# Macaron block: routed experts, windowed attention with sinks, routed experts again

A Trainium2 kernel in raw Bass, and a series of changes to it. Each change is traced through the code, then its result is given.

The kernel routes 8 batches of 512 tokens to 16 experts, runs the experts in pairs, applies attention with a window and 4 sink keys, and then runs a second routed expert phase. Each engine has its own instruction stream inside one block, stepping over batches or expert pairs with a loop whose first and last turns are unrolled. Semaphores such as `r_diff`, `a_var` and `a_xn` carry the order between engines, and `Bank.take` makes the tensor engine wait until the last reader of a PSUM bank is done. Inside the vector engine, `link` raises `vec_chain` and waits for the new count, and each loop turn must raise it by a fixed number. Routing results are scattered to DRAM slots by GPSIMD, four DMAs of 16 counts per group.

## The inputs

The reference program's inputs, by name, type and shape:

~~~text
L0_attn_x: float32 [8, 512, 128]
L0_attn_Wq: float32 [128, 128]
L0_attn_Wk: float32 [128, 64]
L0_attn_Wv: float32 [128, 64]
L0_attn_Wo: float32 [128, 128]
L0_attn_head_scales: float32 [8]
L0_attn_head_dirs: float32 [8, 3]
L0_ffn_gate_w: float32 [16, 128]
L0_ffn_w1: float32 [16, 128, 512]
L0_ffn_w2: float32 [16, 512, 128]
~~~

## The kernel

This version passes the check below. Parts that the changes do not touch are left out, as marked.

~~~python
from contextlib import ExitStack
import numpy as np
import concourse.bass as bass
from concourse import mybir
F32 = mybir.dt.float32
BF16 = mybir.dt.bfloat16
I32 = mybir.dt.int32
ALU = mybir.AluOpType
ACT = mybir.ActivationFunctionType
X = mybir.AxisListType.X
P = 128
B, T, D = 8, 512, 128
TOKENS = B * T
TILES = TOKENS // P
TB = T // P
H, KV, HD = 8, 4, 16
G = H // KV
SINKS = 4
E, FF = 16, 512
CAP = 320
PAIRS = E // 2
HALF = P // 2
PC = 2 * CAP // P
FC = FF // P
ROW = D + 4
MEAN, RSTD, WEIGHT, TOKEN = D, D + 1, D + 2, D + 3
NOWHERE = 8000.0
EPS = 1e-5
SCALE = 0.25
MASKED = -1e30
Q_PARTS = (0, 0, 0, 1, 1, 2)
K_PARTS = (1, 0, 2, 0, 1, 0)
NP = len(Q_PARTS)
KR = NP * HD
MR = KV * 3
DG = KV * HD
def constants():
    p = np.arange(P)
    q = np.arange(P)
    f, cols = {}, {}
    def add(name, a):
        a = np.ascontiguousarray(a, np.float32).reshape(P, -1)
        f[name] = a
        cols[name] = a.shape[1]
# ... lines 45 to 61 left out
    def addh(name, a):
        h[name] = np.ascontiguousarray(a, np.float32).reshape(P, -1)
        hc[name] = h[name].shape[1]
# ... lines 65 to 88 left out
class Count:
    def __init__(self, sem):
        self.sem, self.base, self.local, self.turn = sem, 0, 0, None
    def enter(self, turn, per):
        self.base, self.local, self.turn, self.per = self.value(), 0, turn, per
    def leave(self, turns):
        assert self.local == self.per, (self.sem, self.local, self.per)
        self.base, self.local, self.turn = self.base + turns * self.per, 0, None
    def value(self):
        at = self.base + self.local
        return at if self.turn is None else self.turn * self.per + at
    def up(self):
        self.local += 1
        return self.value()
class Bank:
    def __init__(self):
        self.last = None
    def take(self, eng, i, sem, reads, wait=lambda eng, s, value: eng.wait_ge(s, value)):
        if self.last is not None:
            s, value, at = self.last
            v = value(at if isinstance(at, int) == isinstance(i, int) else i - 1)
            if not isinstance(v, int) or v > 0:
                wait(eng, s, v)
        self.last = (sem, reads, i)
    def drain(self, eng, i):
        s, value, at = self.last
        eng.wait_ge(s, value(at if isinstance(at, int) else i - 1))
def macaron(nc, x, Wq, Wk, Wv, Wo, head_scales, head_dirs, gate_w, w1, w2, out):
    cf, at, ch, ath, kr_ones, fresh_rows = constants()
# ... lines 118 to 122 left out
    slots_d = [nc.dram_tensor(f"slots{i}", (E * CAP, ROW), F32, kind="Internal").ap() for i in range(2)]
    x1_d = nc.dram_tensor("x1", (TOKENS, D), F32, kind="Internal").ap()
# ... lines 125 to 132 left out
    with ctx:
        def sb(name, shape, dt=F32):
            return ctx.enter_context(nc.sbuf_tensor(name, shape, dt))
        def sem(name):
            return ctx.enter_context(nc.semaphore(name))
# ... lines 138 to 222 left out
        sc = [ctx.enter_context(nc.psum_tensor(f"sc{i}", [P, 2, 512], F32)) for i in range(2)]
        b4, b5, b6, b7 = (ctx.enter_context(nc.psum_tensor(f"b{i}", [P, 512], F32)) for i in (4, 5, 6, 7))
# ... lines 225 to 307 left out
        N_WEIGHTS = 7
        ST = TB - 1
        def wait(eng, s, value):
            if not isinstance(value, int) or value > 0:
                eng.wait_ge(s, value)
        def wait_apart(eng, s, value):
            if isinstance(value, int):
                return wait(eng, s, value)
            value = eng.to_reg(value)
            eng.wait_ge(tables_in, 48)
            eng.wait_ge(s, value)
        def has(i, n):
            return not isinstance(i, int) or 0 <= i < n
        def sweep(eng, step, start, lo, hi, stop, counts=()):
            for i in range(start, lo):
                step(i)
            with eng.Fori(lo, hi) as i:
                for c, per in counts:
                    c.enter(i - lo, per)
                step(i)
            for c, per in counts:
                c.leave(hi - lo)
            for i in range(hi, stop):
                step(i)
# ... lines 332 to 343 left out
        R_LO, R_HI = 2, B - 2
        E_LO, E_HI = 1, PAIRS - 1
        E2_LO, E2_HI = 2, PAIRS - 2
        A_LO, A_HI = 2, B - 3
        def tiles(n, k):
            return xall[:, bass.ds(n, k), :]
        block = ctx.enter_context(nc.Block())
        @block.sync
        def _(sp):
# ... lines 353 to 371 left out
            sp.dma_start(dirs[:].rearrange("p h c -> p (h c)"),
                         head_dirs.rearrange("h c -> (h c)").unsqueeze(0).to_broadcast([P, H * 3])).then_inc(weights_in, 16)
            sp.dma_start(hs4[:, :], head_scales.unsqueeze(0).to_broadcast([P, H])).then_inc(weights_in, 16)
            sp.dma_start(kT[KR:KR + MR].rearrange("r k t p -> r k (t p)"), ones_d).then_inc(weights_in, 16)
            def experts(phase):
# ... lines 377 to 421 left out
        def _(pe):
# ... lines 423 to 427 left out
            def r_turn(g, i, g_of):
                pe.wait_ge(r_xn, g + 1)
                bank4.take(pe, i, r_xnT, lambda i: g_of(i) + 1)
                for t in range(TB):
                    last = turn(b4[:, P * t:P * (t + 1)], xn[:, t, :], ident)
                last.then_inc(r_turned, 1)
            def r_logit(g, i, g_of):
                pe.wait_ge(r_xnT, g + 1)
                bank7.take(pe, i, r_diff, lambda i: g_of(i) + 1)
                for t in range(TB):
                    last = mm(b7[:, E * t:E * (t + 1)], xnT[:, t, :], gwT[:, :], start=(t == 0), stop=(t == TB - 1), skip_group_check=True)
                last.then_inc(r_logits, 1)
            def r_ranks(g, i, g_of):
                pe.wait_ge(r_onehot, g + 1)
                bank7.take(pe, i, r_based, lambda i: g_of(i) + 1)
                mm(b7[:, 0:TB * E], tab16["upto"], onehot[:].rearrange("p t e -> p (t e)"), start=True, stop=False, skip_group_check=True)
                for t in range(TB):
                    last = mm(b7[:, E * (t + 1):E * (TB + 1)].rearrange("p (t e) -> p t e", e=E), tab16["ones"],
                              onehot[:, t:t + 1, :].to_broadcast([P, TB - t, E]), start=False, stop=(t == TB - 1), skip_group_check=True)
                last.then_inc(r_rank, 1)
            def route_step(k, j, u):
                if has(k + 1, B):
                    r_turn(k + 1, k, lambda i: i + 1)
                if has(k, B):
                    r_ranks(k, k, lambda i: i)
                if has(k + 1, B):
                    r_logit(k + 1, k, lambda i: i + 1)
            sweep2(pe, route_step, -1, R_LO, R_HI, B)
            def experts(phase):
                g0 = PAIRS * phase
                def turn_in(p):
                    g = p + g0
                    pe.wait_ge(e_xn, g + 1)
                    wait(pe, e_rows, max(g - 2, g0) if isinstance(p, int) else g - 2)
                    for c in range(PC):
                        last = turn(b4[:, P * c:P * (c + 1)] if c < 4 else b5[:, 0:P], en[:, c, :], ident)
                    last.then_inc(e_turned, 1)
                def up(p, a):
                    g = p + g0
                    pe.wait_ge(w1_in[a], (g + 1) * 16)
                    if a == 0:
                        pe.wait_ge(e_xT, g + 1)
                    for f in range(FC):
                        wait(pe, e_gelu, (g * 2 + a - 1) * FC + f + 1)
                        mm(hid[f], w1s[a][:, P * f:P * (f + 1)], enT[:, :, HALF * a:HALF * (a + 1)],
                           start=True, stop=True).then_inc(e_hid, 1)
                def down(p, a):
                    g = p + g0
                    pe.wait_ge(w2_in[a], (g + 1) * 16)
                    wait(pe, e_yT[a], g)
                    for f in range(FC):
                        pe.wait_ge(e_gelu, (g * 2 + a) * FC + f + 1)
                        last = mm(yps[a], w2s[a][:, f, :], hT[a][:, f, :], start=(f == 0), stop=(f == FC - 1))
                    last.then_inc(e_yps[a], 1)
                def turn_back(p):
                    g = p + g0
                    for a in range(2):
                        pe.wait_ge(e_yT[a], g + 1)
                    if has(p + 2, PAIRS):
                        pe.wait_ge(e_xT, g + 3)
                    else:
                        pe.wait_ge(e_rows, g)
                    for c in range(PC):
                        last = turn(b4[:, P * c:P * (c + 1)] if c < 4 else b5[:, 0:P], yT[:, c, :], ident)
                    last.then_inc(e_back, 1)
                def step(p):
                    if has(p, PAIRS):
                        up(p, 0)
                    if has(p - 1, PAIRS):
                        down(p - 1, 1)
                    if has(p, PAIRS):
                        up(p, 1)
                    if has(p + 1, PAIRS):
                        turn_in(p + 1)
# ... lines 502 to 518 left out
            def a_turn(bb, b):
                pe.wait_ge(a_xn, bb + 1)
                bank6.take(pe, b, a_xnT, lambda b: b + 4)
                for t in range(TB):
                    last = turn(b6[:, P * t:P * (t + 1)], an[:, t, :], ident)
                last.then_inc(a_turned, 1)
            def a_project(bb, b, half):
                pe.wait_ge(a_xnT, bb + 1)
                bank6.take(pe, b, a_qkv_copied, lambda b: (b + 2) * 2 + half + 1)
                for u in range(2):
                    last = mm(b6[:, 2 * D * u:2 * D * (u + 1)], anT[:, 2 * half + u, :], wqkv[:, :],
                              start=(u == 0), stop=(u == 1), skip_group_check=True)
                last.then_inc(a_qkv, 1)
            def turn_q(n, t, bb, b, d):
                pe.wait_ge(a_stacked, bb * 2 + (t // 2 + 1))
                bank4.take(pe, b, q_copied, lambda b: b * TB + d + 1)
                for h in range(H):
                    last = turn(b4h[0:KR, P * h:P * (h + 1)], qs[:, t, h, :], identb)
                last.then_inc(q_turned, 1)
            def turn_k(n, t, b, d):
                bank4.take(pe, b, k_copied, lambda b: b * TB + d + 1)
                for j in range(KV):
                    last = turn(b4h[0:KR, P * j:P * (j + 1)], ks[:, t, j, :], identb)
                last.then_inc(k_turned, 1)
# ... lines 543 to 555 left out
            def sink_scores(t, b):
                bank7.take(pe, b, ps_diff, lambda b: b * ST + t)
                cols = b7[:, 0:H * SINKS].rearrange("p (h s) -> p h s", s=SINKS)
                if t == 1:
                    mm(cols, identb, tab16["sink1"].unsqueeze(1).to_broadcast([P, H, SINKS]), start=True, stop=False, skip_group_check=True)
                for h in range(H):
                    last = mm(cols[:, h, :], qT[0:KR, h // G, h % G, t, :], kT[0:KR, h // G, 0, 0:SINKS],
                              start=(t > 1 and h == 0), stop=(h == H - 1), skip_group_check=True)
                last.then_inc(sink_ready, 1)
            def turned_scores(n, t, h, more):
# ... lines 566 to 568 left out
                for jj in range(2):
                    j = 2 * h + jj
                    bank = sc[h][:, jj, :].rearrange("p (b g q) -> p b g q", b=2, g=G)
                    lo = 0 if t else 1
                    mm(bank[:, lo:], identb, tab16["turned_window"].rearrange("p (b q) -> p b q", b=2)[:, lo:].unsqueeze(2).to_broadcast([P, 2 - lo, G, P]),
                       start=True, stop=False, skip_group_check=True)
                    for kb in range(lo, 2):
                        last = mm(bank[:, kb], kT[:, j, t - 1 + kb, :], qT[:, j, :, t, :], start=False, stop=(kb == 1), skip_group_check=True)
                last.then_inc(st_ready, 1)
            def turn_max(n, b, d):
                pe.wait_ge(nm_split, n + 1)
                bank6.take(pe, b, nm_copied, lambda b: b * TB + d + 1)
                for g in range(G):
                    last = turn(b6h[KR:KR + MR, P * g:P * (g + 1)], nm3[:, g].rearrange("p k c -> p (k c)"), identb)
                last.then_inc(nm_turned, 1)
            def turn_sinks(t, bb, b):
                pe.wait_ge(ps_exp, bb * ST + t)
                bank6.take(pe, b, ps_copied, lambda b: b * ST + t if t < ST else b * ST)
                turn(b6[0:H * SINKS, 0:P], psk[t % 2][:, :], ident).then_inc(ps_turned, 1)
            def sink_values(b):
                bank7.take(pe, b, a_vsink, lambda b: b + 1, wait_apart)
                pe.wait_ge(v_copied, b * TB + 1)
                mm(b7[0:H * SINKS, 0:P], tab["repeat"][0:SINKS, :],
                   vaug[0:SINKS, 0, :, 0:P].rearrange("p j (u c) -> p u j c", u=2)[:, :, :, 0:HD], start=True, stop=True).then_inc(a_vs, 1)
            def values(n, t, h, bb):
# ... lines 594 to 596 left out
                pe.wait_ge(st_exp, n * 2 + h + 1)
                first = 0 if t else 1
                for j in (2 * h, 2 * h + 1):
                    for kb in range(first, 2):
                        last = mm(b5[:, 0:G * P], vcols[:, t - 1 + kb, P * j:P * (j + 1)], probs[t % 2][:, j, kb].rearrange("p g q -> p (g q)"),
                                  start=(j == 0 and kb == first), stop=(t == 0 and j == KV - 1), skip_group_check=True)
                if h == 1:
                    if t:
# ... lines 605 to 609 left out
            def turn_sums(n, b, d):
                pe.wait_ge(u_copied, n + 1)
                bank6.take(pe, b, o_normed, lambda b: b * TB + d + 1)
                for g in range(G):
                    last = turn(b6[:, P * g:P * (g + 1)], ou[:, g, :], ident)
                last.then_inc(u_turned, 1)
            def turn_out(n, b, d):
                pe.wait_ge(o_normed, n + 1)
                bank4.take(pe, b, o_copied, lambda b: b * TB + d + 1)
                turn(b4[:, 0:P], on[:, :], ident).then_inc(o_turned, 1)
            def project(n, b, d):
                pe.wait_ge(o_copied, n + 1)
                bank7.take(pe, b, x_added, lambda b: b * TB + d + 1)
                mm(b7[:, 0:D], oT[:, :], wo[:, :], start=True, stop=True).then_inc(wo_ready, 1)
            def step(b):
                for t in range(TB):
# ... lines 626 to 675 left out
        def _(act):
            act.wait_ge(gw_turned, 1)
            nc.scalar.copy(gwT[:, :], b6[:, 0:E]).then_inc(gw_copied, 1)
            def normalise(n0, dst, r, nb, which=range(TB)):
                for t in which:
                    ins = nc.scalar.activation(dst[:, t, :], tiles(n0 + t, 1).rearrange("p a d -> p (a d)"), ACT.Identity,
                                               scale=r[:, t:t + 1], bias=nb[:, t:t + 1])
                return ins
            def r_norm_wait(g):
                wait_apart(act, r_turned, g)
                wait_apart(act, r_shift, g + 1)
            def r_copy(g):
                act.wait_ge(r_turned, g + 1)
                wait(act, r_logits, g)
                nc.scalar.copy(xnT[:].rearrange("p t c -> p (t c)"), b4[:, :]).then_inc(r_xnT, 1)
            def r_exps(g):
                act.wait_ge(r_diff, g + 1)
                nc.scalar.activation(lexp[:].rearrange("p t e -> p (t e)"), ldiff[:].rearrange("p t e -> p (t e)"), ACT.Exp).then_inc(r_exp, 1)
            def route_step(k, j, u):
                if has(k + 1, B):
                    r_norm_wait(k + 1)
                    normalise((k + 1) * TB, xn, rstd[(u + 1) % 2], nbias).then_inc(r_xn, 1)
                    r_copy(k + 1)
                if has(k, B):
                    r_exps(k)
                    wait_apart(act, x_in[u], j * 16 + 16)
                    wait_apart(act, scattered[u], j * (16 * TB))
                    nc.scalar.copy(pay[u][:, :, 0:D], tiles(k * TB, TB)).then_inc(r_payx, 1)
            sweep2(act, route_step, -1, R_LO, R_HI, B)
            def experts(phase):
                g0 = PAIRS * phase
                nc.scalar.activation(ready[:, phase:phase + 1], tab["ident"][:, 0:1], ACT.Gelu_apprx_tanh)
                def gelus(p, a):
                    g = p + g0
                    wait(act, e_yps[a], g)
                    for f in range(FC):
                        act.wait_ge(e_hid, (g * 2 + a) * FC + f + 1)
                        nc.scalar.activation(hT[a][:, f, :], hid[f], ACT.Gelu_apprx_tanh).then_inc(e_gelu, 1)
                def y_copy(p, a):
                    g = p + g0
                    act.wait_ge(e_yps[a], g + 1)
                    wait(act, e_back, g)
                    nc.scalar.copy(yT[:, :, HALF * a:HALF * (a + 1)], yps[a].rearrange("p (c q) -> p c q", c=PC)).then_inc(e_yT[a], 1)
                def step(p):
                    if has(p, PAIRS):
                        gelus(p, 0)
                    if has(p - 1, PAIRS):
                        y_copy(p - 1, 1)
                    if has(p, PAIRS):
                        gelus(p, 1)
                        y_copy(p, 0)
                sweep(act, step, 0, E_LO, E_HI, PAIRS + 1)
            experts(0)
            def a_norm_wait(bb):
                wait_apart(act, a_turned, bb)
                wait_apart(act, a_shift, bb + 1)
            def qkv_copy(bb, half):
                act.wait_ge(a_qkv, bb * 2 + half + 1)
                wait(act, a_roped, bb * 2)
                ps = b6[:, :].rearrange("p (u h d) -> p u h d", u=2, d=HD)
                nc.scalar.copy(qkv[:, 2 * half:2 * half + 2], ps[:, :, 0:H + KV])
                nc.scalar.copy(vall[:, bass.ds(bb * TB + 2 * half, 2)].rearrange("p u k d -> p u (k d)"),
                               b6[:, :].rearrange("p (u c) -> p u c", u=2)[:, :, D + KV * HD:]).then_inc(a_qkv_copied, 1)
            def step(b):
                for t in range(TB):
# ... lines 741 to 755 left out
                    for h in range(2):
# ... lines 757 to 765 left out
                        if h == 0 and t == 2 and has(b + 3, B) and has(k, TILES):
                            a_norm_wait(b + 3)
                            normalise((b + 3) * TB, an, arstd, anbias, (0, 1))
                        if h == 0 and t == 3 and has(b - 1, B):
                            r_norm_wait(b - 1 + B)
# ... lines 771 to 777 left out
                        nc.scalar.copy(oT[:, :], b4[:, 0:P]).then_inc(o_copied, 1)
                    if t == 2 and has(b + 3, B):
                        if has(k, TILES):
                            ins = normalise((b + 3) * TB, an, arstd, anbias, (2, 3))
                        else:
                            a_norm_wait(b + 3)
                            ins = normalise((b + 3) * TB, an, arstd, anbias)
                        ins.then_inc(a_xn, 1)
                    if t == 3 and has(b - 1, B):
                        normalise((b - 1) * TB, xn, rstd[0], nbias, (2, 3)).then_inc(r_xn, 1)
                    if has(c, TILES):
                        act.wait_ge(nm_turned, c + 1)
                        nc.scalar.copy(qT[KR:KR + MR, :, :, tc, :].rearrange("r k g q -> r g k q"),
                                       b6h[KR:KR + MR, 0:G * P].rearrange("r (g q) -> r g q", g=G).unsqueeze(2).to_broadcast([MR, G, KV, P])).then_inc(nm_copied, 1)
                        if tc:
                            act.wait_ge(ps_diff, b * ST + tc)
                            wait(act, ps_turned, b * ST + tc - 2)
                            nc.scalar.activation(psk[tc % 2][:, :], psd[:].rearrange("p h s -> p (h s)"), ACT.Exp).then_inc(ps_exp, 1)
                    if t < 2 and has(b + 2, B):
                        qkv_copy(b + 2, t)
                    if t == 3 and has(b - 1, B):
                        r_copy(b - 1 + B)
                    if t == 3 and has(b + 3, B):
                        act.wait_ge(a_turned, b + 4)
                        wait(act, a_qkv, (b + 3) * 2)
                        nc.scalar.copy(anT[:].rearrange("p t c -> p (t c)"), b6[:, :]).then_inc(a_xnT, 1)
                    if t == 0 and has(b - 2, B):
                        wait_apart(act, scattered[0], (b - 2) * (16 * TB) + 16 * TB * 4)
                        nc.scalar.copy(pay[0][:, :, 0:D], tiles((b - 2) * TB, TB)).then_inc(r_payx, 1)
                        r_exps(b - 2 + B)
            sweep(act, step, -3, A_LO, A_HI, B + 2)
            experts(1)
        @block.vector
        def _(dve):
            v = nc.vector
            chain = Count(vec_chain)
            def link(ins, wait=wait):
                ins.then_inc(vec_chain, 1)
                wait(dve, vec_chain, chain.up())
            dve.wait_ge(tables_in, 48)
            def fresh_ranks():
                v.tensor_copy(base[:, :], tab["base"])
                link(v.tensor_copy(tok_now[:, :], tab["token"]))
            def means(n0, st, m, ve, done):
                for t in range(TB):
                    ins = v.bn_stats(st[:, t, :], tiles(n0 + t, 1).rearrange("p a d -> p (a d)"))
                link(ins, wait_apart)
                for t in range(TB):
                    ins = v.bn_aggr(m[:, t, :], st[:, t, :])
                link(ins)
                v.tensor_scalar(ve[:, :], m[:, :, 1], EPS, None, ALU.add).then_inc(done, 1)
            def shift(m, r, nb, done):
                v.scalar_tensor_tensor(nb[:, :], m[:, :, 0], -1.0, r[:, :], ALU.mult, ALU.mult).then_inc(done, 1)
            def r_shift_of(g, s):
                dve.wait_ge(r_rstd, g + 1)
                wait(dve, r_xn, g)
                shift(mv[s], rstd[s], nbias, r_shift)
            def r_route(g, s, before):
                logits = b7[:, 0:TB * E].rearrange("p (t e) -> p t e", e=E)
                dve.wait_ge(r_logits, g + 1)
                link(v.tensor_reduce(lmax[:, :], logits, X, ALU.max))
                v.tensor_tensor(ldiff[:], logits, lmax[:, :].unsqueeze(2).to_broadcast([P, TB, E]), ALU.subtract).then_inc(r_diff, 1)
                dve.wait_ge(r_diff, g + 1)
                link(v.scalar_tensor_tensor(cand[:], ldiff[:], 0.0, tab["descend"].unsqueeze(1).to_broadcast([P, TB, E]), ALU.is_equal, ALU.mult))
                link(v.tensor_reduce(first[:, :], cand[:], X, ALU.max))
                v.tensor_tensor(onehot[:], cand[:], first[:, :].unsqueeze(2).to_broadcast([P, TB, E]), ALU.is_equal).then_inc(r_onehot, 1)
                wait(dve, scattered[s], before)
                v.tensor_copy(pay[s][:, :, MEAN], mv[s][:, :, 0])
                v.tensor_copy(pay[s][:, :, RSTD], rstd[s][:, :])
                v.tensor_copy(pay[s][:, :, TOKEN], tok_now[:, :])
                v.tensor_scalar(tok_now[:, :], tok_now[:, :], float(T), None, ALU.add)
            def r_place(g, s):
                dve.wait_ge(r_rank, g + 1)
                link(v.tensor_tensor(place[:], b7[:, 0:TB * E].rearrange("p (t e) -> p t e", e=E),
                                     base[:, :].unsqueeze(1).to_broadcast([P, TB, E]), ALU.add))
                v.tensor_tensor(base[:, :], b7[:, TB * E:(TB + 1) * E], base[:, :], ALU.add).then_inc(r_based, 1)
                link(v.tensor_tensor(place[:], place[:], onehot[:], ALU.mult))
                v.tensor_scalar(limit[:, :], first[:, :], -float(CAP), float((E + 1) * CAP), ALU.mult, ALU.add)
                link(v.tensor_reduce(slot[:, :], place[:], X, ALU.add))
                dve.wait_ge(r_exp, g + 1)
                link(v.tensor_reduce(lsum[:, :], lexp[:], X, ALU.add))
                link(v.tensor_scalar(lsum[:, :], lsum[:, :], 2.0, None, ALU.mult))
                v.reciprocal(pay[s][:, :, WEIGHT], lsum[:, :])
                link(v.tensor_tensor(valid[:, :], slot[:, :], limit[:, :], ALU.is_lt))
                link(v.scalar_tensor_tensor(slot[:, :], slot[:, :], NOWHERE, valid[:, :], ALU.subtract, ALU.mult))
                v.tensor_scalar(slot_i[s][:, :], slot[:, :], NOWHERE, None, ALU.add).then_inc(r_slots, 1)
            def route_step(k, j, u):
                if has(k + 1, B):
                    r_shift_of(k + 1, (u + 1) % 2)
                if has(k, B):
                    r_route(k, u, j * (16 * TB))
                if has(k + 2, B):
                    dve.wait_ge(x_in[u], j * 16 + 32)
                    means((k + 2) * TB, stats, mv[u], veps, r_var)
                if has(k, B):
                    r_place(k, u)
            fresh_ranks()
            sweep2(dve, route_step, -2, R_LO, R_HI, B, [(chain, 2 * ROUTE_LINKS)])
            def experts(phase):
                g0 = PAIRS * phase
                def norm(p):
                    g = p + g0
                    dve.wait_ge(rows_in, (g + 1) * 16)
                    wait(dve, e_turned, g)
                    for c in range(PC):
                        r = rows[:, bass.ds(p, 1), c, :].rearrange("p a w -> p (a w)")
                        ins = v.tensor_scalar(en[:, c, :], r[:, 0:D], r[:, MEAN:MEAN + 1], r[:, RSTD:RSTD + 1], ALU.subtract, ALU.mult)
                    ins.then_inc(e_xn, 1)
                def copy_in(p):
                    g = p + g0
                    dve.wait_ge(e_turned, g + 1)
                    wait(dve, e_hid, g * (2 * FC))
                    v.tensor_copy(enT[:, 0:4, :].rearrange("p c q -> p (c q)"), b4[:, :])
                    v.tensor_copy(enT[:, 4, :], b5[:, 0:P]).then_inc(e_xT, 1)
                def add_back(p, u, before):
                    g = p + g0
                    wait(dve, e_scattered[u], before * (16 * PC))
                    r = rows[:, bass.ds(p, 1)].rearrange("p a c w -> p (a c) w")
                    v.tensor_copy(ytok[u][:, :], r[:, :, TOKEN])
                    dve.wait_ge(e_back, g + 1)
                    for c in range(PC):
                        ins = v.scalar_tensor_tensor(yrow[u][:, c, :], b4[:, P * c:P * (c + 1)] if c < 4 else b5[:, 0:P],
                                                     r[:, c, WEIGHT:WEIGHT + 1], r[:, c, 0:D], ALU.mult, ALU.add)
                    ins.then_inc(e_rows, 1)
                def step(p, j, u):
                    if has(p + 1, PAIRS):
                        norm(p + 1)
                        copy_in(p + 1)
                    if has(p - 1, PAIRS):
                        add_back(p - 1, (u + 1) % 2, j + (u - 1) + g0 // 2)
                sweep2(dve, step, -1, E2_LO, E2_HI, PAIRS + 1)
            experts(0)
            dve.wait_ge(weights_in, 16 * N_WEIGHTS)
            v.tensor_scalar(wqkv[:, 0:D], wqkv[:, 0:D], SCALE, None, ALU.mult)
            v.tensor_scalar(hs4[:, :], hs4[:, :], 1.0 / SCALE, None, ALU.mult).then_inc(weights_scaled, 1)
            dve.wait_ge(weights_scaled, 1)
            fresh_ranks()
            def maxima(n, t, b):
                for h in range(2):
                    wait_apart(dve, s_ready, n * 2 + h + 1)
                    lo = 0 if t else P
                    for i in range(H // 2):
                        ins = v.tensor_tensor_reduce(junk[:, H // 2 * h + i, lo:], sc[h][:, i // G, 2 * P * (i % G) + lo:2 * P * (i % G + 1)], tab16["window"][:, lo:],
                                                     scale=1.0, scalar=MASKED, op0=ALU.add, op1=ALU.max, accum_out=mx[:, H // 2 * h + i:H // 2 * h + i + 1])
                    ins.then_inc(s_maxed, 1)
                sinks = b7[:, 0:H * SINKS].rearrange("p (h s) -> p h s", s=SINKS)
                if t:
                    dve.wait_ge(sink_ready, b * ST + t)
                    link(v.tensor_reduce(nsink[:, :], sinks, X, ALU.max, negate=True))
                    link(v.scalar_tensor_tensor(nm[:, :], mx[:, :], -1.0, nsink[:, :], ALU.mult, ALU.min))
                else:
                    dve.wait_ge(s_maxed, n * 2 + 2)
                    link(v.tensor_scalar(nm[:, :], mx[:, :], -1.0, None, ALU.mult))
                wait(dve, nm_turned, n)
                m3 = nm3[:].rearrange("p g k c -> p k g c")
                mg = nm[:, :].rearrange("p (k g) -> p k g", g=G)
                rg = nrest[:, :].rearrange("p (k g) -> p k g", g=G)
                link(v.tensor_copy(m3[:, :, :, 0], mg))
                link(v.tensor_tensor(rg, mg, m3[:, :, :, 0], ALU.subtract))
                link(v.tensor_copy(m3[:, :, :, 1], rg))
                v.tensor_tensor(m3[:, :, :, 2], rg, m3[:, :, :, 1], ALU.subtract).then_inc(nm_split, 1)
                if t:
                    wait(dve, ps_exp, b * ST + t - 1)
                    v.tensor_tensor(psd[:], sinks, nm[:, :].unsqueeze(2).to_broadcast([P, H, SINKS]), ALU.add).then_inc(ps_diff, 1)
            def bend(bb):
                dve.wait_ge(a_roped, bb * 2 + 2)
                q3 = roped[:, :, 0:H, 0:3]
                d4 = dirs[:].unsqueeze(1).to_broadcast([P, TB, H, 3])
                link(v.tensor_tensor(dprod[:], q3, d4, ALU.mult))
                link(v.tensor_reduce(dsum[:], dprod[:], X, ALU.add))
                link(v.tensor_tensor(dscaled[:], dsum[:], hs4[:, :].unsqueeze(1).to_broadcast([P, TB, H]), ALU.mult))
                link(v.tensor_tensor(dprod[:], dscaled[:].unsqueeze(3).to_broadcast([P, TB, H, 3]), d4, ALU.mult))
                link(v.tensor_tensor(q3, q3, dprod[:], ALU.add))
                link(v.tensor_copy(part1[:], roped[:]))
                v.tensor_tensor(rest[:], roped[:], part1[:], ALU.subtract).then_inc(a_bent, 1)
            q5 = qs[:].rearrange("p t h (s d) -> p t h s d", s=NP)
            k5 = ks[:].rearrange("p t h (s d) -> p t h s d", s=NP)
            def stack(bb, half):
                if half == 0:
                    dve.wait_ge(a_bent, bb + 1)
                    link(v.tensor_copy(part2[:], rest[:]))
                wait(dve, k_turned, (bb - 1) * TB + 2 * half + 2)
                two = slice(2 * half, 2 * half + 2)
                v.tensor_tensor(q5[:, two, :, 5, :], rest[:, two, 0:H], part2[:, two, 0:H], ALU.subtract)
                v.tensor_tensor(k5[:, two, :, 2, :], rest[:, two, H:], part2[:, two, H:], ALU.subtract)
                for t in (2 * half, 2 * half + 1):
                    v.tensor_copy(q5[:, t, :, 0:3, :], part1[:, t, 0:H].unsqueeze(2).to_broadcast([P, H, 3, HD]))
                    v.tensor_copy(q5[:, t, :, 3:5, :], part2[:, t, 0:H].unsqueeze(2).to_broadcast([P, H, 2, HD]))
                    v.tensor_copy(k5[:, t, :, 1:6:2, :], part1[:, t, H:].unsqueeze(2).to_broadcast([P, KV, 3, HD]))
                    ins = v.tensor_copy(k5[:, t, :, 0:5:4, :], part2[:, t, H:].unsqueeze(2).to_broadcast([P, KV, 2, HD]))
                ins.then_inc(a_stacked, 1)
            def add(n):
                dve.wait_ge(wo_ready, n + 1)
                xf = tiles(n, 1).rearrange("p a d -> p (a d)")
                v.tensor_tensor(xf, b7[:, 0:D], xf, ALU.add).then_inc(x_added, 1)
            def output(n):
                dve.wait_ge(u_turned, n + 1)
                o5 = b6[:, 0:G * P].rearrange("p (g u j d) -> p g u j d", g=G, u=2, d=HD)
                link(v.reciprocal(rden[:], o5[:, :, 1, :, 0]))
                wait(dve, o_turned, n)
                v.tensor_tensor(on[:, :].rearrange("p (j g d) -> p g j d", g=G, d=HD), o5[:, :, 0],
                                rden[:].unsqueeze(3).to_broadcast([P, G, KV, HD]), ALU.mult).then_inc(o_normed, 1)
            def step(b):
                for t in range(TB):
                    k = b * TB + t
                    c, f = k + 1, k - 2
                    if t == 1 and has(b, B):
                        dve.wait_ge(a_vs, b + 1)
                        wait(dve, pv_ready, b * TB)
                        v.tensor_tensor(vsink[:], b7[0:H * SINKS, 0:P].unsqueeze(1).to_broadcast([H * SINKS, G, P]),
                                        tab["own_head"][0:H * SINKS, :].rearrange("p (g c) -> p g c", g=G), ALU.mult).then_inc(a_vsink, 1)
                    if has(c, TILES):
                        maxima(c, (t + 1) % TB, b)
                    if has(f, TILES):
                        output(f)
                    if t == 0:
                        if has(b + 1, B):
                            stack(b + 1, 0)
                        if has(b - 2, B):
                            r_route(b - 2 + B, 0, (b - 2) * (16 * TB) + 16 * TB * 4)
                    if t == 1:
                        if has(b + 1, B):
                            stack(b + 1, 1)
                        if has(b + 3, B):
                            dve.wait_ge(x1_in, (b + 4) * 16)
                            wait(dve, a_xn, b + 3)
                            means((b + 3) * TB, astats, amv, aveps, a_var)
                    if t == 2:
                        if has(b + 3, B):
                            dve.wait_ge(a_rstd, b + 4)
                            shift(amv, arstd, anbias, a_shift)
                        last_batch = isinstance(b, int) and b == B
                        if has(b - 2, B) and not last_batch:
                            r_place(b - 2 + B, 0)
                        if has(b - 1, B):
                            dve.wait_ge(x_added, b * TB)
                            dve.wait_ge(r_xn, b - 1 + B)
                            means((b - 1) * TB, stats, mv[0], veps, r_var)
                        if last_batch:
                            r_place(b - 2 + B, 0)
                    if t == 3:
                        if has(b - 1, B):
                            r_shift_of(b - 1 + B, 0)
                        if has(b + 2, B):
                            bend(b + 2)
                    if has(f, TILES):
                        add(f)
            sweep(dve, step, -3, A_LO, A_HI, B + 2, [(chain, ATTENTION_LINKS)])
            experts(1)
        @block.gpsimd
        def _(pool):
            gp = nc.gpsimd
            chain = Count(pool_chain)
            def link(ins):
                ins.then_inc(pool_chain, 1)
                pool.wait_ge(pool_chain, chain.up())
            gp.memset(vaug[:], 0.0).then_inc(pool_chain, 1)
            pool.wait_ge(pool_chain, chain.up())
            gp.memset(vaug[:, :, :, DG:DG + HD], 1.0)
            pool.wait_ge(tables_in, 48)
            def rstds(g, ve, r, var, done):
                pool.wait_ge(var, g + 1)
                gp.tensor_tensor(r[:, :], ve[:, :], tab["nhalf"], ALU.pow).then_inc(done, 1)
            def scatter(g, s, phase):
                wait_apart(pool, r_slots, g + 1)
                wait_apart(pool, r_payx, g + 1)
                for t in range(TB):
                    gp.indirect_dma_start(out=slots_d[phase], out_offset=bass.IndirectOffsetOnAxis(ap=slot_i[s][:, t:t + 1], axis=0),
                                          in_=pay[s][:, t, :], in_offset=None, bounds_check=E * CAP - 1, oob_is_err=False).then_inc(scattered[s], 16)
            def route_step(k, j, u):
                if has(k + 2, B):
                    rstds(k + 2, veps, rstd[u], r_var, r_rstd)
                if has(k, B):
                    if isinstance(k, int) and k == 0:
                        pool.wait_ge(fresh_out[0], 16 * PAIRS)
                    scatter(k, u, 0)
            sweep2(pool, route_step, -2, R_LO, R_HI, B)
            def experts(phase):
                g0 = PAIRS * phase
                to = out_rows if phase else x1_d
                def step(p, j, u):
                    wait_apart(pool, e_rows, p + g0 + 1)
                    for c in range(PC):
                        gp.indirect_dma_start(out=to, out_offset=bass.IndirectOffsetOnAxis(ap=ytok[u][:, c:c + 1], axis=0),
                                              in_=yrow[u][:, c, :], in_offset=None, bounds_check=TOKENS - 1, oob_is_err=False).then_inc(e_scattered[u], 16)
                sweep2(pool, step, 0, E2_LO, E2_HI, PAIRS)
            pool.wait_ge(x_copied, 16)
            experts(0)
            def rope(bb):
                half, h = HD // 2, H + KV
                wait(pool, a_bent, bb)
                for u in range(2):
                    pool.wait_ge(a_qkv_copied, bb * 2 + u + 1)
                    two = slice(2 * u, 2 * u + 2)
                    gp.tensor_tensor(roped[:, two], qkv[:, two], cos4[:, two].unsqueeze(2).to_broadcast([P, 2, h, HD]), ALU.mult)
                    gp.tensor_tensor(rtmp[:, two, :, 0:half], qkv[:, two, :, half:], sin4[:, two, 0:half].unsqueeze(2).to_broadcast([P, 2, h, half]), ALU.mult)
                    link(gp.tensor_tensor(rtmp[:, two, :, half:], qkv[:, two, :, 0:half], sin4[:, two, half:].unsqueeze(2).to_broadcast([P, 2, h, half]), ALU.mult))
                    gp.tensor_tensor(roped[:, two], roped[:, two], rtmp[:, two], ALU.add).then_inc(a_roped, 1)
            def step(b):
                for t in range(TB):
# ... lines 1078 to 1083 left out
                    if t == 1 and has(b + 3, B):
                        rstds(b + 3, aveps, arstd, a_var, a_rstd)
                    if t == 1 and has(b + 2, B):
                        rope(b + 2)
# ... lines 1088 to 1091 left out
                    if t == 3 and has(b - 2, B):
                        scatter(b - 2 + B, 0, 1)
            sweep(pool, step, -3, A_LO, A_HI, B + 2, [(chain, 2)])
            pool.wait_ge(out_written, 16 * B)
            experts(1)
ROUTE_LINKS = 12
ATTENTION_LINKS = 44
_INS = ["L0_attn_x", "L0_attn_Wq", "L0_attn_Wk", "L0_attn_Wv", "L0_attn_Wo", "L0_attn_head_scales", "L0_attn_head_dirs",
        "L0_ffn_gate_w", "L0_ffn_w1", "L0_ffn_w2"]
def kernel(**inputs):
# ... lines 1102 to 1107 left out
    for name in _INS:
        a = _np.ascontiguousarray(inputs[name])
        arrays[f"in_{name}"] = a
        args.append(nc.dram_tensor(f"in_{name}", a.shape, _mybir.dt.from_np(a.dtype), kind="ExternalInput").ap())
    out = nc.dram_tensor("out", (B, T, D), F32, kind="ExternalOutput").ap()
    macaron(nc, *args, out)
    r = _run(nc, [arrays], core_ids=[0])
    return r.results[0]["out"]
~~~

## The check

Each version is built for the chip and then run in the instruction-level simulator with its race detector on. The run must end, and the outputs must be finite and agree with the reference within bounds. A version can fail by a data race (a PSUM bank conflict among them), a semaphore race, a deadlock, NaN or inf, wrong values, a read of memory that it has not written, or a refusal by the build. The simulator fills memory that was never written with NaN and refuses most reads of bytes that still belong to an earlier tile.

## Change 1, to the kernel above

This one passes the check and is taken as given; some later changes start from it.

~~~diff
--- before.py
+++ after.py
@@ -814,6 +814,11 @@
             def link(ins, wait=wait):
                 ins.then_inc(vec_chain, 1)
                 wait(dve, vec_chain, chain.up())
+            def mark(ins):
+                ins.then_inc(vec_chain, 1)
+                return chain.up()
+            def need(value):
+                wait(dve, vec_chain, value)
             dve.wait_ge(tables_in, 48)
             def fresh_ranks():
                 v.tensor_copy(base[:, :], tab["base"])
~~~

## Change 2, on top of change 1

~~~diff
--- before.py
+++ after.py
@@ -840,29 +840,35 @@
             def r_route(g, s, before):
                 logits = b7[:, 0:TB * E].rearrange("p (t e) -> p t e", e=E)
                 dve.wait_ge(r_logits, g + 1)
-                link(v.tensor_reduce(lmax[:, :], logits, X, ALU.max))
-                v.tensor_tensor(ldiff[:], logits, lmax[:, :].unsqueeze(2).to_broadcast([P, TB, E]), ALU.subtract).then_inc(r_diff, 1)
-                dve.wait_ge(r_diff, g + 1)
-                link(v.scalar_tensor_tensor(cand[:], ldiff[:], 0.0, tab["descend"].unsqueeze(1).to_broadcast([P, TB, E]), ALU.is_equal, ALU.mult))
-                link(v.tensor_reduce(first[:, :], cand[:], X, ALU.max))
-                v.tensor_tensor(onehot[:], cand[:], first[:, :].unsqueeze(2).to_broadcast([P, TB, E]), ALU.is_equal).then_inc(r_onehot, 1)
+                largest = mark(v.tensor_reduce(lmax[:, :], logits, X, ALU.max))
                 wait(dve, scattered[s], before)
                 v.tensor_copy(pay[s][:, :, MEAN], mv[s][:, :, 0])
+                need(largest)
+                v.tensor_tensor(ldiff[:], logits, lmax[:, :].unsqueeze(2).to_broadcast([P, TB, E]), ALU.subtract).then_inc(r_diff, 1)
                 v.tensor_copy(pay[s][:, :, RSTD], rstd[s][:, :])
+                dve.wait_ge(r_diff, g + 1)
+                candidates = mark(v.scalar_tensor_tensor(cand[:], ldiff[:], 0.0, tab["descend"].unsqueeze(1).to_broadcast([P, TB, E]), ALU.is_equal, ALU.mult))
                 v.tensor_copy(pay[s][:, :, TOKEN], tok_now[:, :])
+                need(candidates)
+                chosen = mark(v.tensor_reduce(first[:, :], cand[:], X, ALU.max))
                 v.tensor_scalar(tok_now[:, :], tok_now[:, :], float(T), None, ALU.add)
+                need(chosen)
+                v.tensor_tensor(onehot[:], cand[:], first[:, :].unsqueeze(2).to_broadcast([P, TB, E]), ALU.is_equal).then_inc(r_onehot, 1)
             def r_place(g, s):
+                dve.wait_ge(r_exp, g + 1)
+                mark(v.tensor_reduce(lsum[:, :], lexp[:], X, ALU.add))
+                v.tensor_scalar(limit[:, :], first[:, :], -float(CAP), float((E + 1) * CAP), ALU.mult, ALU.add)
                 dve.wait_ge(r_rank, g + 1)
-                link(v.tensor_tensor(place[:], b7[:, 0:TB * E].rearrange("p (t e) -> p t e", e=E),
-                                     base[:, :].unsqueeze(1).to_broadcast([P, TB, E]), ALU.add))
+                placed = mark(v.tensor_tensor(place[:], b7[:, 0:TB * E].rearrange("p (t e) -> p t e", e=E),
+                                              base[:, :].unsqueeze(1).to_broadcast([P, TB, E]), ALU.add))
                 v.tensor_tensor(base[:, :], b7[:, TB * E:(TB + 1) * E], base[:, :], ALU.add).then_inc(r_based, 1)
-                link(v.tensor_tensor(place[:], place[:], onehot[:], ALU.mult))
-                v.tensor_scalar(limit[:, :], first[:, :], -float(CAP), float((E + 1) * CAP), ALU.mult, ALU.add)
-                link(v.tensor_reduce(slot[:, :], place[:], X, ALU.add))
-                dve.wait_ge(r_exp, g + 1)
-                link(v.tensor_reduce(lsum[:, :], lexp[:], X, ALU.add))
-                link(v.tensor_scalar(lsum[:, :], lsum[:, :], 2.0, None, ALU.mult))
+                need(placed)
+                mark(v.tensor_tensor(place[:], place[:], onehot[:], ALU.mult))
+                doubled = mark(v.tensor_scalar(lsum[:, :], lsum[:, :], 2.0, None, ALU.mult))
+                need(doubled)
+                slotted = mark(v.tensor_reduce(slot[:, :], place[:], X, ALU.add))
                 v.reciprocal(pay[s][:, :, WEIGHT], lsum[:, :])
+                need(slotted)
                 link(v.tensor_tensor(valid[:, :], slot[:, :], limit[:, :], ALU.is_lt))
                 link(v.scalar_tensor_tensor(slot[:, :], slot[:, :], NOWHERE, valid[:, :], ALU.subtract, ALU.mult))
                 v.tensor_scalar(slot_i[s][:, :], slot[:, :], NOWHERE, None, ALU.add).then_inc(r_slots, 1)
~~~

The change reorders `r_route` and `r_place`, replacing most `link` calls with `mark` and later `need` calls, and updates `base` before `need(placed)`. Two things are to be checked: whether the sum into `place` has its old `base` values although `base` is overwritten with no wait between, and whether `need(placed)` also guarantees the `lsum` reduction before `lsum` is doubled.

The sum into `place` reads `base` through `.unsqueeze(1).to_broadcast([P, TB, E])`: 16 values per partition, each read for all four `t`, 64 reads, the last 16 at elements 48 to 63. The next vector instruction, `v.tensor_tensor(base[:, :], b7[:, TB * E:(TB + 1) * E], base[:, :], ALU.add)`, rewrites those 16 values within its own 16 elements. `mark` attaches an increment and returns the count, without a wait; the wait, `need(placed)`, stands behind the rewrite. The Trainium skill's page "VectorE: DVE Perf Modes" says that the drain between two vector ops is no data-visibility fence and that an op which is not held starts earlier. Program order alone therefore does not close the read.

With `n` the count at entry, the `lsum` reduction takes `vec_chain` to `n + 1` and `placed` takes it to `n + 2`. Both increments come from vector instructions, and `need(placed)` is met only with both, so the doubling of `lsum` behind it is ordered. The write to `base` still has no order against the preceding read, which is a data race in the first `r_place`.

Verdict: it fails with a data race.

Result: the version failed with a data race.

~~~text
RaceCondition: Single-core race (core 0)
WRITE(base) without proper synchronization with prior op READ(base) which is DVE instruction #43, but this WRITE is only synchronized with DVE instructions through #39.
Prior Instruction I-4427 : DVE TensorTensor wait:S[r_rank]>=1 out=[dt.float32@place_set:[[64, 128], [1, 64]]] in=[dt.float32@b7_set:[[512, 128], [1, 64]], dt.float32@base_set:[[16, 128], [0, 4], [1, 16]]] op=AluOpType.add  update:S[vec_chain]++1
Current Instruction I-4428 : DVE TensorTensor out=[dt.float32@base_set:[[16, 128], [1, 16]]] in=[dt.float32@b7_set+64:[[512, 128], [1, 16]], dt.float32@base_set:[[16, 128], [1, 16]]] op=AluOpType.add  update:S[r_based]++1
~~~

## Change 3, on top of change 1

~~~diff
--- before.py
+++ after.py
@@ -840,29 +840,36 @@
             def r_route(g, s, before):
                 logits = b7[:, 0:TB * E].rearrange("p (t e) -> p t e", e=E)
                 dve.wait_ge(r_logits, g + 1)
-                link(v.tensor_reduce(lmax[:, :], logits, X, ALU.max))
-                v.tensor_tensor(ldiff[:], logits, lmax[:, :].unsqueeze(2).to_broadcast([P, TB, E]), ALU.subtract).then_inc(r_diff, 1)
-                dve.wait_ge(r_diff, g + 1)
-                link(v.scalar_tensor_tensor(cand[:], ldiff[:], 0.0, tab["descend"].unsqueeze(1).to_broadcast([P, TB, E]), ALU.is_equal, ALU.mult))
-                link(v.tensor_reduce(first[:, :], cand[:], X, ALU.max))
-                v.tensor_tensor(onehot[:], cand[:], first[:, :].unsqueeze(2).to_broadcast([P, TB, E]), ALU.is_equal).then_inc(r_onehot, 1)
+                largest = mark(v.tensor_reduce(lmax[:, :], logits, X, ALU.max))
                 wait(dve, scattered[s], before)
                 v.tensor_copy(pay[s][:, :, MEAN], mv[s][:, :, 0])
+                need(largest)
+                v.tensor_tensor(ldiff[:], logits, lmax[:, :].unsqueeze(2).to_broadcast([P, TB, E]), ALU.subtract).then_inc(r_diff, 1)
                 v.tensor_copy(pay[s][:, :, RSTD], rstd[s][:, :])
+                dve.wait_ge(r_diff, g + 1)
+                candidates = mark(v.scalar_tensor_tensor(cand[:], ldiff[:], 0.0, tab["descend"].unsqueeze(1).to_broadcast([P, TB, E]), ALU.is_equal, ALU.mult))
                 v.tensor_copy(pay[s][:, :, TOKEN], tok_now[:, :])
+                need(candidates)
+                chosen = mark(v.tensor_reduce(first[:, :], cand[:], X, ALU.max))
                 v.tensor_scalar(tok_now[:, :], tok_now[:, :], float(T), None, ALU.add)
+                need(chosen)
+                v.tensor_tensor(onehot[:], cand[:], first[:, :].unsqueeze(2).to_broadcast([P, TB, E]), ALU.is_equal).then_inc(r_onehot, 1)
             def r_place(g, s):
+                dve.wait_ge(r_exp, g + 1)
+                mark(v.tensor_reduce(lsum[:, :], lexp[:], X, ALU.add))
                 dve.wait_ge(r_rank, g + 1)
-                link(v.tensor_tensor(place[:], b7[:, 0:TB * E].rearrange("p (t e) -> p t e", e=E),
-                                     base[:, :].unsqueeze(1).to_broadcast([P, TB, E]), ALU.add))
+                placed = mark(v.tensor_tensor(place[:], b7[:, 0:TB * E].rearrange("p (t e) -> p t e", e=E),
+                                              base[:, :].unsqueeze(1).to_broadcast([P, TB, E]), ALU.add))
+                v.tensor_scalar(limit[:, :], first[:, :], -float(CAP), float((E + 1) * CAP), ALU.mult, ALU.add)
+                need(placed)
+                own = mark(v.tensor_tensor(place[:], place[:], onehot[:], ALU.mult))
                 v.tensor_tensor(base[:, :], b7[:, TB * E:(TB + 1) * E], base[:, :], ALU.add).then_inc(r_based, 1)
-                link(v.tensor_tensor(place[:], place[:], onehot[:], ALU.mult))
-                v.tensor_scalar(limit[:, :], first[:, :], -float(CAP), float((E + 1) * CAP), ALU.mult, ALU.add)
-                link(v.tensor_reduce(slot[:, :], place[:], X, ALU.add))
-                dve.wait_ge(r_exp, g + 1)
-                link(v.tensor_reduce(lsum[:, :], lexp[:], X, ALU.add))
-                link(v.tensor_scalar(lsum[:, :], lsum[:, :], 2.0, None, ALU.mult))
+                doubled = mark(v.tensor_scalar(lsum[:, :], lsum[:, :], 2.0, None, ALU.mult))
+                need(own)
+                slotted = mark(v.tensor_reduce(slot[:, :], place[:], X, ALU.add))
+                need(doubled)
                 v.reciprocal(pay[s][:, :, WEIGHT], lsum[:, :])
+                need(slotted)
                 link(v.tensor_tensor(valid[:, :], slot[:, :], limit[:, :], ALU.is_lt))
                 link(v.scalar_tensor_tensor(slot[:, :], slot[:, :], NOWHERE, valid[:, :], ALU.subtract, ALU.mult))
                 v.tensor_scalar(slot_i[s][:, :], slot[:, :], NOWHERE, None, ALU.add).then_inc(r_slots, 1)
~~~

The change reorders `r_route` and `r_place`, replacing most `link` calls with `mark` and later `need` calls, and updates `base` after the `onehot` product. Two things are to be checked: whether each read of `lsum`, `place` and `slot` follows a wait covering its last write, and whether `r_exp` and `scattered[s]` can reach their awaited counts before `r_based` and `r_diff` respectively rise.

With `n` the `vec_chain` count at entry, `r_place` marks the `lsum` reduction as `n + 1`, `placed` as `n + 2`, `own` as `n + 3`, `doubled` as `n + 4` and `slotted` as `n + 5`. `need(placed)` requires the first two, and it precedes the product's read of `place`, the doubling of `lsum` and the rewrite of `base`. `need(own)` precedes the reduction into `slot`, `need(doubled)` the `reciprocal`, `need(slotted)` the `is_lt`. Two links make seven; with three marks in `r_route` and two links in `means`, `ROUTE_LINKS` stays 12.

`r_exps(k)` waits for `r_diff`, raised in `r_route` of its own group. Ahead of it, `r_copy(k + 1)` asks for `r_logits` at `k + 1`, and `r_logit(k)` needs `r_based` only at `k`, the preceding group's. `r_turn(k + 1)` comes before `r_ranks(k)` on its queue. `scattered[s]` counts earlier scatters of that buffer, 4 × 16 each, and these wait for `r_slots` and `r_payx` of earlier groups. In these steps neither awaited count needs the rise that now follows it; in attention `r_exps(b - 2 + B)` stands at the scalar engine's `t == 0` and `r_place` at the vector engine's `t == 2`.

Verdict: it passes the check.

Result: the version passed the check.

## Change 4, on top of change 3

~~~diff
--- before.py
+++ after.py
@@ -998,6 +998,9 @@
                         wait(dve, pv_ready, b * TB)
                         v.tensor_tensor(vsink[:], b7[0:H * SINKS, 0:P].unsqueeze(1).to_broadcast([H * SINKS, G, P]),
                                         tab["own_head"][0:H * SINKS, :].rearrange("p (g c) -> p g c", g=G), ALU.mult).then_inc(a_vsink, 1)
+                    if t == 2 and has(b + 3, B):
+                        dve.wait_ge(a_rstd, b + 4)
+                        shift(amv, arstd, anbias, a_shift)
                     if has(c, TILES):
                         maxima(c, (t + 1) % TB, b)
                     if has(f, TILES):
@@ -1015,9 +1018,6 @@
                             wait(dve, a_xn, b + 3)
                             means((b + 3) * TB, astats, amv, aveps, a_var)
                     if t == 2:
-                        if has(b + 3, B):
-                            dve.wait_ge(a_rstd, b + 4)
-                            shift(amv, arstd, anbias, a_shift)
                         last_batch = isinstance(b, int) and b == B
                         if has(b - 2, B) and not last_batch:
                             r_place(b - 2 + B, 0)
~~~

The change moves the `a_rstd` wait and the `shift` call from after `output` to before `maxima` at `t == 2`, with the reordered routing code in place. Two things are to be checked: whether the `a_xn` wait before `means` at `t == 1` still protects `anbias` from an early overwrite, and whether GPSIMD can raise `a_rstd` to `b + 4` without the `maxima` and `output` that now follow.

At `t == 1` the vector queue takes `wait(dve, a_xn, b + 3)` and then `means` for batch `b + 3`; the moved `shift` is at `t == 2` of that `step`, behind the wait. The last `normalise` instruction of a batch raises `a_xn` by one, so a count of `b + 3` covers the reads of batches 0 to `b + 2`. `a_norm_wait` had each of those batches follow its own `shift`, which closes the previous write of `anbias` too. At `b = -3` there is neither reader nor writer before it.

`a_rstd` reaches `b + 4` in `rstds(b + 3, aveps, arstd, a_var, a_rstd)` at GPSIMD's `t == 1`, which waits for `a_var` at `b + 4`, raised at the end of `means`. Ahead on that queue, the `scatter` at `t == 3` of the preceding turn handles group `b - 3 + B`. It needs `r_slots`, which the reordered `r_place` raises last, at that turn's `t == 2`, and `r_payx`, from its `t == 0`. The `maxima` and `output` behind the new wait supply none of these counts.

Verdict: it passes the check.

Result: the version passed the check.
